# A change to a kernel

A Trainium2 kernel in raw Bass. Each change is traced through the code before it is run; then its result is given, and at the end why.

## The inputs

From the reference program:

~~~python
kernel_name = 'mk_seq_preln_d1_jaxref_r8_ef38d2'
~~~

The reference program's inputs, by name, type and shape:

~~~text
L0_attn_x: float32 [4, 512, 128]
L0_attn_Wq: float32 [128, 1024]
L0_attn_Wk: float32 [128, 1024]
L0_attn_Wv: float32 [128, 1024]
L0_attn_Wr: float32 [1024, 128]
L0_ffn_Wqkv: float32 [6, 128, 3072]
L0_ffn_q_scale: float32 [6, 64]
L0_ffn_k_scale: float32 [6, 64]
L0_ffn_Wo: float32 [6, 1024, 128]
L0_ffn_ln_g: float32 [6, 128]
L0_ffn_ln_b: float32 [6, 128]
L0_ffn_W1: float32 [6, 128, 682]
L0_ffn_b1: float32 [6, 682]
L0_ffn_W2: float32 [6, 341, 128]
L0_ffn_b2: float32 [6, 128]
~~~

## The kernel

This version passes the check below. Parts that the changes do not touch are left out, as marked.

~~~python
from contextlib import ExitStack
import concourse.bass as bass
from concourse import mybir
F32 = mybir.dt.float32
BF16 = mybir.dt.bfloat16
ALU = mybir.AluOpType
ACT = mybir.ActivationFunctionType
AX = mybir.AxisListType
P = 128
E = 128
HEADS = 16
DH = 64
INNER = HEADS * DH
PAIRS = HEADS // 2
BATCH = 4
SEQ = 512
TPB = SEQ // P
# ... lines 18 to 31 left out
class Sig:
# ... lines 33 to 35 left out
    def at(self, unit, event=None):
        n = self.per - 1 if event is None else event
        value = (unit + self.lag) * self.per + n + 1
        assert not isinstance(value, int) or value >= 0
        return value
def build(nc, x, wq, wk, wv, wr, w1, w2, b2, rot, qsc, wqk, wvt, wos, lngt, lnbt, b1t, out):
    pe, act, dve, pool, sp = nc.tensor, nc.scalar, nc.vector, nc.gpsimd, nc.sync
    with ExitStack() as keep:
        def sb(name, shape, dt=F32, ctx=keep):
            return ctx.enter_context(nc.sbuf_tensor(name, shape, dt))
        bank = [keep.enter_context(nc.psum_tensor(f'bank{i}', [P, 512], F32)) for i in range(8)]
# ... lines 47 to 49 left out
        s_c = keep.enter_context(nc.semaphore('s_const'))
        passed = {}
        def settle(eng):
            k = str(eng.engine)
            if k not in passed:
                passed[k] = keep.enter_context(nc.semaphore(f'passed{len(passed)}'))
            eng.sem_inc(passed[k], 1)
        identb = sb('identb', [P, P], BF16)
        stats = sb('stats', [P, TPB, 6])
        mv = sb('mv', [P, TPB, 2])
        veps = sb('veps', [P, TPB])
        rstd = sb('rstd', [P, TPB])
        mhalf = sb('mhalf', [P, 64])
        def in_dma(engine, sem, dst, src):
            engine.dma_start(dst, src).then_inc(sem, 16)
        x_t = x.rearrange('b (t p) e -> p (b t) e', p=P)
        out_t = out.rearrange('b (t p) e -> p (b t) e', p=P)
        band = sb('band', [P, 2, 512], BF16)
        XT = [sb(f'XT{i}', [P, SEQ + 1]) for i in range(2)]
        X2S = sb('X2S', [P, TPB, E])
        IND = sb('IND', [P, WIN])
        WU = sb('WU', [P, 8, 512])
        WVS = sb('WVS', [DH, 512])
        WOS = sb('WOS', [DH, 512])
        KZ = [sb(f'KZ{i}', [P, PAIRS, 2, WIN + SEQ // 2]) for i in range(2)]
        s_k = keep.enter_context(nc.semaphore('s_k'))
        UNITS = BATCH * PAIRS
        STEPS1 = UNITS * TPB
        AHEAD = 3
        FAR = 3.0e38
        def since(n):
            return max(n, 0)
        with ExitStack() as ctx:
            def sbl(name, shape, dt=F32):
                return sb(name, shape, dt, ctx)
            def event(name):
                return ctx.enter_context(nc.semaphore(name))
            W0 = sbl('W0', [P, 3, INNER])
            WR = sbl('WR', [P, PAIRS, E])
            XNT = sbl('XNT', [P, BATCH * SEQ])
            XN0 = sbl('XN0', [P, TPB, E])
            QT = [sbl(f'QT{i}', [P, SEQ]) for i in range(2)]
            KT = [sbl(f'KT{i}', [P, SEQ]) for i in range(2)]
            V = [sbl(f'V{i}', [P, TPB, P]) for i in range(3)]
            PR = [[sbl(f'PR{i}{e}', [P, SEQ]) for e in range(2)] for i in range(4)]
            PTS = [[sbl(f'PTS{i}{e}', [P, TPB, SEQ]) for e in range(2)] for i in range(2)]
            OT = sbl('OT', [P, SEQ])
            NM = sbl('NM', [P, 4, 2])
            RS = sbl('RS', [P, 4, 2])
            RI = sbl('RI', [P, 4, 2])
            causal = sbl('causal', [P, SEQ + 3 * P])
            s_x = [event(f's_x{b}') for b in range(BATCH)]
            s_wqkv = [event(f's_w{i}') for i in range(3)]
            s_wr = event('s_wr')
            s_own = event('ln_stats')
            s_var = event('ln_var')
            s_rstd = event('ln_rstd')
            s_xn = event('ln_scaled')
            s_xt = event('ln_turned')
            s_xnt = event('ln_kept')
            s_q = event('q_done')
            s_kd = event('k_done')
            s_v = event('v_done')
            s_qkept = event('q_kept')
            s_kkept = event('k_kept')
            s_vkept = event('v_kept')
            s_s = event('scores_done')
            s_max = event('max_done')
            s_exp = event('exp_done')
            s_recip = event('recip_done')
            s_norm = event('probs_normed')
            s_turn = event('probs_turned')
            s_pt = [event(f'probs_kept{e}') for e in range(2)]
            s_av = event('values_done')
            s_okept = event('values_kept')
            s_y = event('out_done')
            s_res = event('residual_added')
            s_vo0 = event('vo_loaded')
            s_vod = event('vo_done')
            s_vok = event('vo_kept')
# ... lines 130 to 136 stand in the diff
                    i = pe.transpose(bank[7][:, t * P:(t + 1) * P], XN0[:, t, :], ident[:, :])
# ... lines 138 to 163 stand in the diff
            def pe_scores(g):
                u, j = divmod(g, TPB)
                if j == 0:
                    pe.wait_ge(s_qkept, u + 1)
                    pe.wait_ge(s_kkept, u + 1)
                pe.wait_ge(s_max, since(2 * g - 2))
                for e in range(2):
                    h = slice(e * DH, (e + 1) * DH)
                    pe.matmul(bank[2 * (g % 2) + e][:, :], QT[u % 2][h, j * P:(j + 1) * P], KT[u % 2][h, :], start=True, stop=True).then_inc(s_s, 1)
            def pe_turn(g):
                for e in range(2):
                    pe.wait_ge(s_norm, 2 * g + e + 1)
                    pe.wait_ge(s_pt[e], g)
                    for k in range(TPB):
                        i = pe.transpose(bank[4 + e][:, k * P:(k + 1) * P], PR[g % 4][e][:, k * P:(k + 1) * P], ident[:, :])
                    i.then_inc(s_turn, 1)
            def pe_values(u, k):
                if k == 0:
# ... lines 182 to 188 stand in the diff
                    i.then_inc(s_av, 1)
            def pe_project_out(u):
# ... lines 191 to 249 stand in the diff
                act.activation(V[u % 3][:, :, :], bank[7][:, :].rearrange('p (t d) -> p t d', t=TPB), ACT.Copy).then_inc(s_vkept, 1)
            def act_keep_values(u):
                act.wait_ge(s_av, u + 1)
                act.wait_ge(s_y, u)
                act.activation(OT[:, :], bank[6][:, :], ACT.Copy).then_inc(s_okept, 1)
            def act_keep_probs(g):
                u, j = divmod(g, TPB)
                act.wait_ge(s_turn, 2 * g + 2)
                act.wait_ge(s_av, since(u - 1))
                act.activation(PTS[u % 2][1][:, :, j * P:(j + 1) * P], bank[5][:, :].rearrange('p (k q) -> p k q', k=TPB), ACT.Copy).then_inc(s_pt[1], 1)
            def act_exp(g, e):
                act.wait_ge(s_max, 2 * g + e + 1)
                act.activation(PR[g % 4][e][:, :], PR[g % 4][e][:, :], ACT.Exp, bias=NM[:, g % 4, e:e + 1], scale=-1.0, accum_out=RS[:, g % 4, e:e + 1]).then_inc(s_exp, 1)
            def act_first_vo(q):
                act.wait_ge(s_vod, q + 1)
# ... lines 265 to 288 stand in the diff
                    dve.bn_stats(stats[:, t, :], X[:, b * TPB + t, :]).then_inc(s_own, 1)
            def dve_ln_var(b):
                dve.wait_ge(s_own, 5 * b + 4)
                for t in range(TPB):
                    i = dve.bn_aggr(mv[:, t, :], stats[:, t, :])
                i.then_inc(s_own, 1)
                dve.wait_ge(s_own, 5 * b + 5)
                dve.tensor_scalar(veps[:, :], mv[:, :, 1], LN_EPS, None, ALU.add).then_inc(s_var, 1)
            def dve_ln_scale(b, t):
                dve.wait_ge(s_rstd, b + 1)
                dve.wait_ge(s_xt, b)
                dve.tensor_scalar(XN0[:, t, :], X[:, b * TPB + t, :], mv[:, t, 0:1], rstd[:, t:t + 1], ALU.subtract, ALU.mult).then_inc(s_xn, 1)
            def dve_keep_k(u):
                dve.wait_ge(s_kd, u + 1)
                dve.wait_ge(s_s, since(8 * (u - 1)))
                dve.tensor_scalar(KT[u % 2][:, :], bank[7][:, :], SCALE, None, ALU.mult).then_inc(s_kkept, 1)
            def dve_mask_max(g, e):
                j = g % TPB
                if g == 0 and e == 0:
                    dve.wait_ge(s_c, 7)
                dve.wait_ge(s_s, 2 * g + e + 1)
                dve.wait_ge(s_turn, since(2 * (g - 4) + e + 1))
                dve.tensor_tensor_reduce(out=PR[g % 4][e][:, :], in0=bank[2 * (g % 2) + e][:, :], in1=causal[:, 3 * P - j * P:3 * P - j * P + SEQ], scale=-1.0, scalar=FAR, op0=ALU.add, op1=ALU.min, accum_out=NM[:, g % 4, e:e + 1]).then_inc(s_max, 1)
            def dve_reciprocal(g):
                dve.wait_ge(s_exp, 2 * g + 2)
                dve.wait_ge(s_norm, since(2 * (g - 4) + 2))
                dve.reciprocal(RI[:, g % 4, :], RS[:, g % 4, :]).then_inc(s_recip, 1)
            def dve_keep_probs(g):
                u, j = divmod(g, TPB)
                dve.wait_ge(s_turn, 2 * g + 1)
                dve.wait_ge(s_av, since(u - 1))
                dve.tensor_copy(PTS[u % 2][0][:, :, j * P:(j + 1) * P], bank[4][:, :].rearrange('p (k q) -> p k q', k=TPB)).then_inc(s_pt[0], 1)
            def dve_residual(u):
                b = u // PAIRS
                dve.wait_ge(s_y, u + 1)
                dve.wait_ge(s_res, u)
                xb = X[:, b * TPB:(b + 1) * TPB, :]
                dve.tensor_tensor(xb, xb, bank[7][:, :].rearrange('p (t e) -> p t e', t=TPB), ALU.add).then_inc(s_res, 1)
            def dve_dense_program():
                dve_ln_stats(0)
# ... lines 329 to 356 stand in the diff
                pool.memset(causal[:, :], 0.0).then_inc(s_c, 1)
                pool.memset(mhalf[:, :], -0.5).then_inc(s_c, 1)
                pool.wait_ge(s_c, 4)
                for m in (ident, identb):
                    pool.affine_select(out=m[:, :], in_=m[:, :], compare_op=ALU.not_equal, fill=1.0, base=0, pattern=[[-1, P]], channel_multiplier=1).then_inc(s_c, 1)
                pool.affine_select(out=causal[:, :], in_=causal[:, :], compare_op=ALU.is_ge, fill=PENALTY, base=3 * P, pattern=[[-1, SEQ + 3 * P]], channel_multiplier=1).then_inc(s_c, 1)
            def pool_ln_rstd(b):
                pool.wait_ge(s_var, b + 1)
                pool.tensor_tensor(rstd[:, :], veps[:, :], mhalf[:, 0:TPB], ALU.pow).then_inc(s_rstd, 1)
            def pool_normalise(g, e):
                pool.wait_ge(s_recip, g + 1)
                pool.tensor_scalar(PR[g % 4][e][:, :], PR[g % 4][e][:, :], RI[:, g % 4, e:e + 1], 1.0, ALU.mult, ALU.mult).then_inc(s_norm, 1)
            def pool_clear(i, g):
                if i < 16:
                    pool.memset(KZ[i % 2][:, i // 2, :, :], 0.0).then_inc(s_k, 1)
                if i == 16:
                    pool.memset(XT[0][:, :], 0.0)
                    pool.memset(XT[1][:, :], 0.0).then_inc(s_k, 1)
                if i == 17:
                    pool.memset(X2S[:, :, :], 0.0).then_inc(s_k, 1)
                if i == 18:
                    pool.memset(IND[:, :], 0.0).then_inc(s_k, 1)
                if i == 19:
                    pool.memset(band[:, :, :], 0.0).then_inc(s_k, 1)
                if i >= 20 and i < 28:
                    w, k = divmod(i - 20, 2)
                    bm = band[w * WIN:(w + 1) * WIN, 1, :].rearrange('p (k h j) -> p k h j', k=2, h=8)[:, k, :, :]
                    sign = -1 if k else 1
                    pool.wait_ge(s_k, i)
                    pool.wait_ge(s_norm, 2 * (g + AHEAD))
                    pool.affine_select(out=bm, in_=bm, compare_op=ALU.is_ge, fill=FORBID, base=0, pattern=[[0, 8], [sign, WIN]], channel_multiplier=-sign).then_inc(s_k, 1)
                    pool.wait_ge(s_k, i + 1)
                if i == 28:
                    pool.tensor_copy(band[:, 0, :], band[:, 1, :]).then_inc(s_k, 1)
                if i == 29:
                    pool.wait_ge(s_k, i)
                    pool.wait_ge(s_norm, 2 * (g + AHEAD))
                    pool.memset(band[0:WIN, 0, :].rearrange('p (k h j) -> p k h j', k=2, h=8)[:, 0, :, :], FORBID).then_inc(s_k, 1)
                    pool.wait_ge(s_k, i + 1)
                if i >= 30 and i < 34:
                    h = i - 30
                    pool.wait_ge(s_k, i)
                    pool.wait_ge(s_norm, 2 * (g + AHEAD))
                    pool.memset(IND[h * WIN:(h + 1) * WIN, h:h + 1], 1.0).then_inc(s_k, 1)
                    pool.wait_ge(s_k, i + 1)
            def pool_dense_program():
                pool_constants()
                pool_ln_rstd(0)
                for g in range(-2, STEPS1):
                    u, j = divmod(g, TPB)
                    if 0 <= g + AHEAD - 1 < STEPS1:
                        pool_normalise(g + AHEAD - 1, 0)
                        pool_normalise(g + AHEAD - 1, 1)
                    if 0 <= u < UNITS - PAIRS and u % PAIRS == 2 and j == 0:
                        pool_ln_rstd(u // PAIRS + 1)
                    if g >= 16:
                        pool_clear((g - 16) // 2 if g % 2 == 0 else 99, g)
            def sp_dense_program():
                in_dma(sp, s_x[0], X[:, 0:TPB, :], x_t[:, 0:TPB, :])
                for i, w in enumerate((wq, wk, wv)):
                    in_dma(sp, s_wqkv[i], W0[:, i, :], w)
                in_dma(sp, s_x[1], X[:, TPB:2 * TPB, :], x_t[:, TPB:2 * TPB, :])
                in_dma(sp, s_wr, WR[:, :, :], wr.rearrange('(c p) e -> p c e', p=P))
                for b in range(2, BATCH):
                    in_dma(sp, s_x[b], X[:, b * TPB:(b + 1) * TPB, :], x_t[:, b * TPB:(b + 1) * TPB, :])
                for q in range(HG):
                    sp.wait_ge(s_vod, q)
                    in_dma(sp, s_vo0, WVS[:, :], wvt[q])
                    in_dma(sp, s_vo0, WOS[:, :], wos[q])
            with nc.Block() as block:
                @block.tensor
                def _(pe_queue):
                    pe_dense_program()
                @block.scalar
                def _(act_queue):
                    act_dense_program()
                @block.vector
                def _(dve_queue):
                    dve_dense_program()
                @block.gpsimd
# ... lines 437 to 441 left out
        with ExitStack() as ctx:
            def sbl(name, shape, dt=F32):
                return sb(name, shape, dt, ctx)
            HALF = SEQ // 2
# ... lines 446 to 448 left out
            TAB = sbl('TAB', [P, 2, 2, 2, SEQ])
# ... lines 450 to 460 left out
            QP = [sbl(f'QP{i}', [P, PAIRS, HALF]) for i in range(2)]
# ... lines 462 to 468 left out
            XNT2 = sbl('XNT2', [P, SEQ])
            W1S = sbl('W1S', [P, 2 * FF])
            W2S = sbl('W2S', [P, len(FFR), E])
            GE = [sbl(f'GE{c}', [P, SEQ]) for c in range(3)]
# ... lines 473 to 520 left out
            f_vo_done = sig('vo', 1, 'pe')
# ... lines 522 to 547 left out
            def sp_load_table(l, part):
                hf, kind = divmod(part, 2)
# ... lines 550 to 553 left out
            def pool_fold_scale(l, part):
                hf, kind = divmod(part, 2)
# ... lines 556 to 561 left out
            def pe_turn_x(hu):
                s, hf = divmod(hu, 2)
# ... lines 564 to 572 left out
            def act_keep_xt(hu):
                s, hf = divmod(hu, 2)
# ... lines 575 to 577 left out
                act.activation(XT[s % 2][DH:P, c0 + 1:c0 + 1 + HALF], bank[7][DH:P, 0:HALF], ACT.Copy).then_inc(l_xt_high_kept.sem, 1)
            def dve_keep_xt(hu):
                s, hf = divmod(hu, 2)
# ... lines 581 to 584 left out
            def front(f):
                hu, kind = divmod(f, 2)
# ... lines 587 to 629 left out
            guess = bank[4][:, HALF:SEQ]
# ... lines 631 to 683 left out
            def act_boundary(s):
                act.wait_ge(s_kz, 128 * (2 * s + 1))
                act.wait_ge(l_scores_done.sem, l_scores_done.at(4 * s - 2))
                act.activation(KZ[1][:, :, :, 0:WIN], KZ[0][:, :, :, HALF:HALF + WIN], ACT.Copy).then_inc(l_boundary.sem, 1)
# ... lines 688 to 697 left out
            def act_keep_u(s, t, w):
# ... lines 699 to 701 left out
                act.activation(U6[(4 * g + w) % 6][:, :], bank[1][:, :], ACT.Copy).then_inc(l_u_kept.sem, 1)
            def pe_scores(s, t, half):
                g = s * TPB + t
                hu = g // 2
                sbk = bank[2 + half]
                if half == 0 and t % 2 == 0:
                    pe.wait_ge(s_kz, 128 * (hu + 1))
                    pe.wait_ge(s_qp, 64 * (hu + 1))
                if half == 0 and t == 2:
                    pe.wait_ge(l_boundary.sem, l_boundary.at(s))
                pe.wait_ge(l_shifted.sem, l_shifted.at(g - 1, half))
                pe.matmul(sbk[:, :], identb[:, :], band[:, 0 if t == 0 else 1, :], start=True, stop=False, skip_group_check=True)
                for pl in range(4):
                    pr = 4 * half + pl
                    for w in range(4):
                        q0 = t % 2 * P + w * WIN
                        o = sbk[w * WIN:(w + 1) * WIN, :].rearrange('p (k h j) -> p h k j', k=2, h=8)
                        m = pe.matmul(o[:, 2 * pl:2 * pl + 2, :, :], QP[t // 2][:, pr, q0:q0 + WIN], KZ[t // 2][:, pr, :, q0:q0 + GRP].rearrange('p h (k j) -> p h k j', k=2), start=False, stop=pl == 3, skip_group_check=True)
                m.then_inc(l_scores_done.sem, 1)
# ... lines 721 to 733 left out
            def act_exp(s, t, half):
                g = s * TPB + t
                act.wait_ge(l_shifted.sem, l_shifted.at(g, half))
                act.activation(PL[half][:, :], PL[half][:, :], ACT.Exp).then_inc(l_exp_done.sem, 1)
# ... lines 738 to 761 left out
            def act_keep_probs(s, t, half):
                g = s * TPB + t
                act.wait_ge(l_probs_turned.sem, l_probs_turned.at(g, half))
                act.wait_ge(l_y_done.sem, l_y_done.at(g - 1))
                act.activation(PTL[half][:, :, :], bank[4][:, :].rearrange('p (i q) -> p i q', i=4), ACT.Copy).then_inc(l_probs_kept.sem, 1)
            def pe_values(s, t, half):
                g = s * TPB + t
                pe.wait_ge(l_probs_kept.sem, l_probs_kept.at(g, half))
                if half == 0:
                    pe.wait_ge(l_u_kept.sem, l_u_kept.at(g))
                    pe.wait_ge(l_x2_done.sem, l_x2_done.at(g - 1))
                    pe.wait_ge(l_xt_low_kept.sem, l_xt_low_kept.at(min((g + 5) // 2, 2 * STEPS - 1)))
                    pe.wait_ge(l_xt_high_kept.sem, l_xt_high_kept.at(min((g + 5) // 2, 2 * STEPS - 1)))
                for gg in range(2):
                    for k in range(2):
                        for w in range(4):
                            if t + w + k == 0:
                                continue
                            u = U6[(4 * g + w - 1 + k) % 6]
                            grp = 2 * half + gg
                            first = half + gg == 0 and (k == 0 or t + w == 0)
                            i = pe.matmul(bank[7][w * WIN:(w + 1) * WIN, 0:E], PTL[half][:, 2 * k + gg, w * WIN:(w + 1) * WIN], u[:, grp * E:(grp + 1) * E], start=first, stop=half + gg + k == 3, skip_group_check=True)
                if half:
                    i.then_inc(l_y_done.sem, 1)
# ... lines 786 to 801 left out
            def act_next_vo(s):
                act.wait_ge(f_vo_done.sem, f_vo_done.at(s))
                act.wait_ge(l_u_done.sem, l_u_done.at(s * TPB - 1))
                act.activation(WU[:, (s + HG) % 8:(s + HG) % 8 + 1, :], bank[6][:, :], ACT.Copy).then_inc(f_vo_kept.sem, 1)
            m3 = bank[6][:, :].rearrange('p (t e) -> p t e', t=TPB)
            def act_keep_low(s):
# ... lines 808 to 810 left out
                act.activation(X2S[:, :, 0:DH], xb[:, :, 0:DH], ACT.Copy).then_inc(f_low_kept.sem, 1)
# ... lines 812 to 923 left out
            def pe_slot(k):
# ... lines 925 to 949 left out
                if here(k):
                    pe_u(*tile(k), 0)
                    pe_scores(*tile(k), 0)
# ... lines 953 to 956 left out
                if here(k):
                    pe_scores(*tile(k), 1)
# ... lines 959 to 964 left out
                if here(k - 1):
                    pe_values(*tile(k - 1), 0)
                if step_at(k - 8, LAST - 1):
                    pe_ffn_up((k - 8) // 4, 4)
                if here(k - 1):
                    pe_values(*tile(k - 1), 1)
# ... lines 971 to 974 left out
            def act_slot(k):
# ... lines 976 to 979 left out
                if here(k):
                    act_exp(*tile(k), 1)
# ... lines 982 to 988 left out
                if here(k):
                    act_keep_probs(*tile(k), 0)
# ... lines 991 to 995 left out
                if here(k):
                    act_keep_probs(*tile(k), 1)
# ... lines 998 to 1014 left out
                if here(k + 1):
                    act_exp(*tile(k + 1), 0)
# ... lines 1017 to 1052 left out
            def pool_slot(k):
# ... lines 1054 to 1073 left out
                if change_at(k + 7, 4):
                    pool_fold_scale(*divmod(k + 7, 16))
                if here(k + 2):
                    pool_normalise(*tile(k + 2), 0)
            def sp_slot(k):
                if step_at(k - 3, LAST - 1):
                    sp_shift((k - 3) // 4)
                if change_at(k + 8, 4):
                    sp_load_table(*divmod(k + 8, 16))
# ... lines 1083 to 1086 left out
                if change_at(k + 7, 2):
                    sp_load_weights(*divmod(k + 7, 16))
# ... lines 1089 to 1125 left out
            def act_layers_program():
                act.preload_act_table_set('natural_log_exp_and_others')
                for b in range(BATCH):
                    r = slice(b * TPB, (b + 1) * TPB)
                    act.activation(XM[:, r, :], X[:, r, :], ACT.Copy).then_inc(lxm.sem, 1)
# ... lines 1131 to 1246 left out
def rotary_constants():
# ... lines 1248 to 1251 left out
    pos = np.arange(SEQ, dtype=f)
# ... lines 1253 to 1255 left out
    power = ((pos - SEQ // 2) / f(WIN // 2)).astype(f)
# ... lines 1257 to 1261 left out
    tables = tables.reshape(2, 2, SEQ, 2, DH // 2)
    return by_layer_and_lane(np.broadcast_to(tables, (HG,) + tables.shape), (1, 0, 5, 2, 4, 3)).reshape(2, P, 2, 2, SEQ)
def kernel(**inputs):
# ... lines 1265 to 1292 left out
    args.append(nc.dram_tensor("out_0_dram", (BATCH, SEQ, E), F32, kind="ExternalOutput").ap())
# ... lines 1294 to 1296 left out
~~~

## The check

Each version is built for the chip and then run in the instruction-level simulator with its race detector on. The run must end, and the outputs must be finite and agree with the reference within bounds. A version can fail by a data race, a semaphore race, a deadlock, NaN or inf, wrong values, a read of memory that it has not written, or a refusal by the build. The simulator fills memory that was never written with NaN and refuses most reads of bytes that still belong to an earlier tile.

## Change 1, to the kernel above

~~~diff
--- before.py
+++ after.py
@@ -130,7 +130,7 @@
             def pe_ln_turn(b):
                 pe.wait_ge(s_xn, TPB * (b + 1))
                 if b:
-                    pe.wait_ge(s_vkept, PAIRS * (b - 1) + 7)
+                    pe.wait_ge(s_res, PAIRS * (b - 1) + 4)
                 else:
                     pe.wait_ge(s_c, 7)
                 for t in range(TPB):
@@ -138,26 +138,30 @@
                 i.then_inc(s_xt, 1)
             def pe_project_q(u):
                 b, p = divmod(u, PAIRS)
+                if u == 0:
+                    pe.wait_ge(s_wqkv[0], 16)
+                pe.wait_ge(s_kkept, u + 1)
+                pe.matmul(bank[7][:, :], W0[:, 0, p * P:(p + 1) * P], XNT[:, b * SEQ:(b + 1) * SEQ], start=True, stop=True).then_inc(s_q, 1)
+            def pe_project_k(u):
+                b, p = divmod(u, PAIRS)
                 if p == 0:
                     pe.wait_ge(s_xnt, b + 1)
                 if u == 0:
-                    pe.wait_ge(s_wqkv[0], 16)
-                pe.wait_ge(s_okept, since(u - 2))
-                pe.matmul(bank[6][:, :], W0[:, 0, p * P:(p + 1) * P], XNT[:, b * SEQ:(b + 1) * SEQ], start=True, stop=True).then_inc(s_q, 1)
-            def pe_project_k(u):
-                b, p = divmod(u, PAIRS)
-                if u == 0:
                     pe.wait_ge(s_wqkv[1], 16)
-                if u >= 3:
-                    pe.wait_ge(s_res, u - 2)
+                if u >= 4:
+                    pe.wait_ge(s_res, u - 3)
                 else:
                     pe.wait_ge(s_vkept, u)
+                if (u - 2) % PAIRS == 3:
+                    pe.wait_ge(s_vok, u // PAIRS + 1)
+                if u % PAIRS == 7 and u < UNITS - 1:
+                    pe.wait_ge(s_xnt, b + 2)
                 pe.matmul(bank[7][:, :], W0[:, 1, p * P:(p + 1) * P], XNT[:, b * SEQ:(b + 1) * SEQ], start=True, stop=True).then_inc(s_kd, 1)
             def pe_project_v(u):
                 b, p = divmod(u, PAIRS)
                 if u == 0:
                     pe.wait_ge(s_wqkv[2], 16)
-                pe.wait_ge(s_kkept, u + 1)
+                pe.wait_ge(s_qkept, min(u + 1, UNITS))
                 for t in range(TPB):
                     i = pe.matmul(bank[7][:, t * P:(t + 1) * P], XNT[:, b * SEQ + t * P:b * SEQ + (t + 1) * P], W0[:, 2, p * P:(p + 1) * P], start=True, stop=True)
                 i.then_inc(s_v, 1)
@@ -182,7 +186,7 @@
                     pe.wait_ge(s_vkept, u + 1)
                     pe.wait_ge(s_pt[0], TPB * (u + 1))
                     pe.wait_ge(s_pt[1], TPB * (u + 1))
-                    pe.wait_ge(s_qkept, min(u + 3, UNITS))
+                    pe.wait_ge(s_okept, u)
                 for e in range(2):
                     i = pe.matmul(bank[6][e * DH:(e + 1) * DH, :], V[u % 3][:, k, e * DH:(e + 1) * DH], PTS[u % 2][e][:, k, :], start=k == 0, stop=k == TPB - 1)
                 if k == TPB - 1:
@@ -191,59 +195,62 @@
                 if u == 0:
                     pe.wait_ge(s_wr, 16)
                 pe.wait_ge(s_okept, u + 1)
-                pe.wait_ge(s_vkept, min(u + 3, UNITS))
-                pe.wait_ge(s_res, u)
-                if u % PAIRS == 2:
-                    pe.wait_ge(s_vok, u // PAIRS + 1)
-                if u % PAIRS == 4 and u < UNITS - PAIRS:
-                    pe.wait_ge(s_xnt, u // PAIRS + 2)
+                if u + 4 <= UNITS:
+                    pe.wait_ge(s_vkept, u + 4)
+                else:
+                    pe.wait_ge(s_res, u)
                 for t in range(TPB):
                     i = pe.matmul(bank[7][:, t * P:(t + 1) * P], OT[:, t * P:(t + 1) * P], WR[:, u % PAIRS, :], start=True, stop=True)
                 i.then_inc(s_y, 1)
             def pe_first_vo(q):
                 pe.wait_ge(s_vo0, 32 * (q + 1))
-                pe.wait_ge(s_vkept, PAIRS * q + 5)
+                pe.wait_ge(s_res, PAIRS * q + 2)
                 for i in range(HG):
                     m = pe.matmul(bank[7][:, i * P:(i + 1) * P], WVS[:, i * P:(i + 1) * P], WOS[:, i * P:(i + 1) * P], start=True, stop=True)
                 m.then_inc(s_vod, 1)
+            def unit(u):
+                return 0 <= u < UNITS
             def pe_dense_program():
                 pe_ln_turn(0)
-                for g in range(-5, STEPS1 + TPB):
-                    u, j = divmod(g, TPB)
-                    if 0 <= g + AHEAD < STEPS1:
-                        pe_scores(g + AHEAD)
-                    if 0 <= g < STEPS1:
-                        pe_turn(g)
-                    if j == 0:
-                        if u + 1 < UNITS:
-                            pe_project_k(u + 1)
-                        if u >= 1:
-                            pe_values(u - 1, 0)
-                    if j == 1:
-                        if u + 1 < UNITS:
-                            pe_project_v(u + 1)
-                        if u >= 1:
-                            pe_values(u - 1, 1)
-                    if j == 2:
-                        if u >= 1:
-                            pe_values(u - 1, 2)
-                            pe_values(u - 1, 3)
-                        if 0 <= u < UNITS - PAIRS and u % PAIRS == 5:
-                            pe_ln_turn(u // PAIRS + 1)
-                        if 0 <= u < UNITS and u % PAIRS == 3:
-                            pe_first_vo(u // PAIRS)
-                    if j == 3:
-                        if u >= 1:
-                            pe_project_out(u - 1)
-                        if u + 2 < UNITS:
+                for h in range(-3, 2 * UNITS + 3):
+                    u, side = divmod(h, 2)
+                    own = h % 2 == 1 and 0 <= u
+                    vo = own and u < UNITS and u % PAIRS == 3
+                    ln = own and u < UNITS - PAIRS and u % PAIRS == 5
+                    if unit(u):
+                        pe_turn(2 * h)
+                    if vo:
+                        pe_first_vo(u // PAIRS)
+                    if ln:
+                        pe_ln_turn(u // PAIRS + 1)
+                    if side == 0 and unit(u + 1):
+                        pe_project_v(u + 1)
+                    if side == 1 and unit(u + 2) and not (vo or ln):
+                        pe_project_k(u + 2)
+                    if unit(u):
+                        pe_turn(2 * h + 1)
+                    if side == 0 and unit(u - 2):
+                        pe_project_out(u - 2)
+                    if side == 1 and unit(u + 2):
+                        if vo or ln:
+                            pe_project_k(u + 2)
+                        else:
                             pe_project_q(u + 2)
+                    if unit(u - 1):
+                        pe_values(u - 1, 2 * side)
+                        pe_values(u - 1, 2 * side + 1)
+                    if side == 1 and unit(u + 2) and (vo or ln):
+                        pe_project_q(u + 2)
+                    if unit((h + 2) // 2):
+                        pe_scores(2 * h + 4)
+                        pe_scores(2 * h + 5)
             def act_ln_keep(b):
                 act.wait_ge(s_xt, b + 1)
                 act.activation(XNT[:, b * SEQ:(b + 1) * SEQ], bank[7][:, :], ACT.Copy).then_inc(s_xnt, 1)
             def act_keep_q(u):
                 act.wait_ge(s_q, u + 1)
                 act.wait_ge(s_s, since(8 * (u - 1)))
-                act.activation(QT[u % 2][:, :], bank[6][:, :], ACT.Copy).then_inc(s_qkept, 1)
+                act.activation(QT[u % 2][:, :], bank[7][:, :], ACT.Copy).then_inc(s_qkept, 1)
             def act_keep_v(u):
                 act.wait_ge(s_v, u + 1)
                 act.wait_ge(s_av, since(u - 2))
@@ -265,24 +272,30 @@
                 act.activation(WU[:, q, :], bank[7][:, :], ACT.Copy).then_inc(s_vok, 1)
             def act_dense_program():
                 act_ln_keep(0)
-                for g in range(-5, STEPS1 + TPB):
-                    u, j = divmod(g, TPB)
-                    if j == 0 and u + 1 < UNITS:
-                        act_keep_q(u + 1)
-                    if j == 2 and u + 1 < UNITS:
+                for h in range(-3, 2 * UNITS + 3):
+                    u, side = divmod(h, 2)
+                    ahead = unit((h + 1) // 2)
+                    if ahead:
+                        act_exp(2 * h + 2, 0)
+                        act_exp(2 * h + 2, 1)
+                    if unit(u):
+                        act_keep_probs(2 * h)
+                    if side == 0 and unit(u + 1):
                         act_keep_v(u + 1)
-                    if j == 3:
-                        if u >= 1:
-                            act_keep_values(u - 1)
-                        if 0 <= u < UNITS - PAIRS and u % PAIRS == 5:
-                            act_ln_keep(u // PAIRS + 1)
-                        if 0 <= u < UNITS and u % PAIRS == 3:
-                            act_first_vo(u // PAIRS)
-                    if 0 <= g < STEPS1:
-                        act_keep_probs(g)
-                    if 0 <= g + AHEAD < STEPS1:
-                        act_exp(g + AHEAD, 0)
-                        act_exp(g + AHEAD, 1)
+                    if side == 1 and unit(u) and u % PAIRS == 3:
+                        act_first_vo(u // PAIRS)
+                    if side == 1 and 0 <= u < UNITS - PAIRS and u % PAIRS == 5:
+                        act_ln_keep(u // PAIRS + 1)
+                    if ahead:
+                        act_exp(2 * h + 3, 0)
+                    if unit(u):
+                        act_keep_probs(2 * h + 1)
+                    if ahead:
+                        act_exp(2 * h + 3, 1)
+                    if side == 1 and unit(u + 2):
+                        act_keep_q(u + 2)
+                    if side == 1 and unit(u - 1):
+                        act_keep_values(u - 1)
             def dve_ln_stats(b):
                 dve.wait_ge(s_x[b], 16)
                 for t in range(TPB):
@@ -329,28 +342,35 @@
                 dve_ln_var(0)
                 for t in range(TPB):
                     dve_ln_scale(0, t)
-                for g in range(-5, STEPS1 + TPB + 1):
-                    u, j = divmod(g, TPB)
-                    if j == 0 and u >= 2:
+                for h in range(-3, 2 * UNITS + 3):
+                    u, side = divmod(h, 2)
+                    ahead = unit((h + 1) // 2)
+                    if ahead:
+                        dve_mask_max(2 * h + 2, 0)
+                        dve_mask_max(2 * h + 2, 1)
+                    if unit(u):
+                        dve_keep_probs(2 * h)
+                    if ahead:
+                        dve_mask_max(2 * h + 3, 0)
+                    if side == 1 and unit(u + 2):
+                        dve_keep_k(u + 2)
+                    if unit(u):
+                        dve_keep_probs(2 * h + 1)
+                    if ahead:
+                        dve_mask_max(2 * h + 3, 1)
+                        dve_reciprocal(2 * h + 2)
+                    if side == 0 and unit(u - 2):
                         dve_residual(u - 2)
-                    if 0 <= g + AHEAD < STEPS1:
-                        dve_mask_max(g + AHEAD, 0)
-                    if 0 <= g + AHEAD - 1 < STEPS1:
-                        dve_reciprocal(g + AHEAD - 1)
-                    if 0 <= g + AHEAD < STEPS1:
-                        dve_mask_max(g + AHEAD, 1)
-                    if 0 <= g < STEPS1:
-                        dve_keep_probs(g)
-                    if j == 0 and u + 1 < UNITS:
-                        dve_keep_k(u + 1)
                     if 0 <= u < UNITS - PAIRS:
                         b, p = divmod(u, PAIRS)
-                        if p == 1 and j == 1:
+                        if p == 1 and side == 0:
                             dve_ln_stats(b + 1)
-                        if p == 1 and j == 3:
+                        if p == 1 and side == 1:
                             dve_ln_var(b + 1)
-                        if p in (3, 4) and j in (1, 3):
-                            dve_ln_scale(b + 1, 2 * (p - 3) + j // 2)
+                        if p in (3, 4):
+                            dve_ln_scale(b + 1, 2 * (p - 3) + side)
+                    if ahead:
+                        dve_reciprocal(2 * h + 3)
             def pool_constants():
                 pool.memset(ident[:, :], 0.0).then_inc(s_c, 1)
                 pool.memset(identb[:, :], 0.0).then_inc(s_c, 1)
~~~

### Trace

1. Hunks in order.
   - `pe_ln_turn(b)`: the guard becomes `s_res >= 8(b-1)+4`.
   - `pe_project_q`: moves from bank 6 to bank 7, behind `s_kkept`. The `s_xnt` wait moves to `pe_project_k`, which also gains `s_res u-3`, `s_vok` and `s_xnt b+2`. `pe_project_v` waits on `s_qkept`.
   - `pe_values`: `s_okept >= u` replaces the `s_qkept` wait.
   - `pe_project_out`: guards become `s_vkept u+4`, or `s_res u` near the end. `pe_first_vo` waits on `s_res 8q+2`.
   - New helper `unit`. The PE, ACT and DVE programs are rewritten over half units `h = -3..66`. `act_keep_q` reads bank 7. Pool and SP are unchanged.

2. Coverage of the loops. PE runs turn(2h), turn(2h+1) for h 0..63, so g is 0..127. Scores(2h+4), (2h+5) run while `unit((h+2)//2)`: h=-2 gives 0,1 and h=61 gives 126,127. DVE and ACT take 2h+2, 2h+3 while `unit((h+1)//2)`: h=-1 gives 0,1 and h=62 gives 126,127. k and q run at h=-3 (unit 0) through h=59 (unit 31); v at h=-2 through h=60. Values(31) run at h=64,65, out(31) at h=66, keep_values(31) at h=65, residual(31) at h=66. `range(-3, 67)` includes 66, so nothing is dropped.

3. Bank 7 order on PE: ln0 k0 q0 v0 k1 q1 v1 k2 q2 v2 k3 q3 v3 out0 k4 q4 v4 out1 vo0 k5 q5 v5 out2 k6 q6 v6 out3 ln1 k7. Is each reader finished before the next write?
   - q(u) waits `s_kkept u+1`, v(u) waits `s_qkept u+1`; each names the preceding reader.
   - k1..k3 wait `s_vkept u`, the previous v. k4 waits `s_res 1`, which is residual(0).
   - out0 waits `s_vkept 4`, its predecessor being v3.
   - vo0 waits `s_res 2` after out1; k5 has `(5-2)%8 == 3` and waits `s_vok 1`. Later cases 13, 21, 29 wait 2, 3, 4.
   - ln1 waits `s_res 4` after out3; k7 waits `s_xnt 2`. k31 has no ln before it and is excluded by `u < UNITS - 1`.

4. The tail of bank 7: out(28) uses `s_vkept 32`, since v31 precedes it at h=60. out(29) at h=62 has out(28) before it and waits `s_res 29`. out(30) waits 30, out(31) waits 31. A PE write concurrent with an ACT or DVE read of this bank would be a collision by the Trainium skill's PSUM page, but every neighbour pair has a completion wait.

5. Bank 6 now holds only values in the dense program. The group stays open from even h to odd h; does another start clear its bits? No other matmul writes bank 6 here, and e=0 and e=1 cover partitions 0-63 and 64-127, different quadrants. k=0 starts each one.

6. Removed `s_qkept min(u+3,...)` protected bank 6 from the old q. With q gone from it, the only earlier reader is `act_keep_values`, covered by the `s_okept >= u` wait in `pe_values`. The old `s_okept u-2` in q is likewise unnecessary. `s_xnt` in k suffices for q and v, which are issued later on PE after that wait.

7. Buffers.
   - QT, KT: keep(u) waits `s_s 8(u-1)`, all scores of u-2. k/q of u+2 come at h=2u+1, first scores of that unit at h=2u+2, behind `s_qkept` and `s_kkept` u+3.
   - V: three slots, keep_v(u) waits `s_av u-2`, meaning values(u-3).
   - PTS: keep_probs waits `s_av u-1`, meaning values(u-2), the same slot.
   - PR, NM: mask(g) waits the turn of g-4, which follows norm, recip and exp of g-4. That chain covers RS too, since exp(g) waits on mask(g).
   - OT: keep_values(u) waits `s_y u`.

8. Score banks 0-3: scores(g) waits `s_max 2g-2`, both masks of g-2. The counts on `s_max`, `s_exp`, `s_norm` and `s_turn` need order (g,0),(g,1). DVE does (2h+2,0),(2h+2,1),(2h+3,0),(2h+3,1); ACT matches; Pool normalises in rising g. The interposed keep_k and keep_probs use other semaphores, so no value is ambiguous.

9. Could the new order lock at start? h=-3: k0, keep_k0, q0, keep_q0. h=-2: v0, scores 0,1. h=-1: DVE masks (0,0),(0,1),(1,0), then keep_k1. PE issues k1 once `s_vkept 1` is met at ACT h=-2, then q1, then scores(2) on `s_max 2`. The masks need only scores 0,1, already issued, and `s_c` 7, which `pe_ln_turn(0)` waits for too. This proceeds.

10. Middle trip h=6 (u=3): turn(12) needs norm from recip(12), DVE h=5. v4 needs `s_qkept 5`, ACT h=5. ACT keep_v4 waits `s_av 2`, values(1), PE h=5. turn(13) needs `s_pt 13` from keep_probs(12), which precedes the later DVE and ACT waits. out1 needs `s_vkept 5`, issued after keep_probs(12), and `s_okept 2`, ACT h=5. scores(17) needs mask(15,1), which follows keep_probs(13) and turn(13). No cycle.

11. h=7 (vo): PE does turn(14), vo, turn(15), k5, values, q5. DVE keep_k5 sits after keep_probs(14) and mask(17,0); turn(15) needs only keep_probs(14) and norms from h=6. ACT first_vo follows keep_probs(14), so `s_vok` arrives before k5 is needed. ACT exp(17,1) waits for DVE mask(17,1), behind keep_k5, which PE reaches. h=11 has the same shape with ln_keep.

12. Layernorm: ln_stats(1) at h=2, ln_var(1) at h=3. Pool reaches rstd(1) at g=8 after normalise(10), whose recip is at DVE h=4; ln_scale starts at h=6, so no circular wait. The four columns are 0,1,2,3 at h=6..9, before ln_turn(1) at h=11. XN0 reuse is held by `s_xt`.

13. Legality: ACT reading bank 7 and PE writing 512 fp32 into it are permitted shapes. `unit` is bound before the block calls. Lines 437-441 are left out; the verdict does not use them.

14. The riskiest access is q's write to bank 7 between k and v, closed by `pe.wait_ge(s_kkept, u + 1)` and by v's `s_qkept` wait. The next riskiest is k after vo or ln, closed by `s_vok` and `s_xnt b+2`. No fault was found, so a pass is expected.

Verdict before the run: it passes the check (chance of passing: 90 in 100).

### Result

The version passed the check. It also gave the right result on a Trainium2 chip.

## Why change 1 passed

A near version read memory that it had not written, or went out of bounds:

~~~text
RuntimeError: Attempt to read data for psum tensor bank6 (id: 7) accessed memory that's uninitialized
~~~

From that version to this one:

~~~diff
--- before.py
+++ after.py
@@ -251,5 +251,5 @@
                 act.wait_ge(s_q, u + 1)
                 act.wait_ge(s_s, since(8 * (u - 1)))
-                act.activation(QT[u % 2][:, :], bank[6][:, :], ACT.Copy).then_inc(s_qkept, 1)
+                act.activation(QT[u % 2][:, :], bank[7][:, :], ACT.Copy).then_inc(s_qkept, 1)
             def act_keep_v(u):
                 act.wait_ge(s_v, u + 1)
~~~

The change moves the Q projection from bank 6 to bank 7, so the most fragile point is bank 7, now shared by K, Q, V, the output projection, `pe_first_vo` and `pe_ln_turn`. Q overwrites K only behind `pe.wait_ge(s_kkept, u + 1)`, and V overwrites Q only behind `pe.wait_ge(s_qkept, min(u + 1, UNITS))`. `act_keep_q` must take its data from the same bank, and `act.activation(QT[u % 2][:, :], bank[7][:, :], ACT.Copy)` does.

The near version differs in that line alone: it still copies `bank[6]`. In the dense program, bank 6 is now written only by `pe_values`, whose first call comes at h=2. ACT calls `act_keep_q(0)` at h=-3, and its `s_q` wait is met by a matmul into bank 7. So the copy reads `bank6` before any write, which is what "accessed memory that's uninitialized" reports. The instruction is not named in the message, but this is likely the first such read.

The deciding rule comes from the code: the copy that takes a matmul's output must name the bank that this matmul wrote. The message supplies the check on unwritten bytes. The near version on a chip is not run; the Trainium skill says PSUM data persists, so QT would likely take stale values there.

The trace in hindsight. Step 3 decided it: it lists the bank 7 writers in issue order and pairs most of them with the wait on the preceding reader; step 4 does the same for the tail. Steps 5 and 6 leave bank 6 to the values alone in the dense program, which is why a Q copy from it would fail. Recounted: h runs -3 to 66, k4 waits `s_res` 1, k5 waits `s_vok` 1, k7 waits `s_xnt` 2, out(28) waits `s_vkept` 32, and `ln_scale` fills columns 0 to 3 at h=6 to 9. The passing run settles the doubt about a cycle in steps 9 to 12 for the simulator, and the correct chip result stands beside it. Lines 437-441 are left out, and no step rested on them.

To carry over. When a matmul's output moves to another PSUM bank, check that the copy behind its semaphore names the new bank, then list every writer of that bank in issue order with the wait on the reader before it.
